# A change to a kernel

A Trainium2 kernel in raw Bass. Each change is traced through the code before it is run; then its result is given, and at the end why.

## The inputs

From the reference program:

~~~python
kernel_name = 'mk_macaron_d1_jaxref_r4_bfeb35'
_drawn_inputs = setup_inputs
def setup_inputs(seed: int=0):
    np.random.seed(seed)
    _w = jnp.asarray
    def _L0_attn_setup():
        import jax, jax.numpy as jnp
        import numpy as np
        B, S, D = (4, 1024, 256)
        H = 16
        HD = D // H
        def feature_map(x):
            return jnp.exp(-jnp.square(x) * 0.5)
        key = jax.random.key(seed)
        ks = jax.random.split(key, 9)
        s = 1.0 / np.sqrt(D)
        return {'x': jax.random.normal(ks[0], (B, S, D), dtype=jnp.float32), 'Wq': jax.random.normal(ks[1], (D, D), dtype=jnp.float32) * s, 'bq': jax.random.normal(ks[2], (D,), dtype=jnp.float32) * s, 'Wk': jax.random.normal(ks[3], (D, D), dtype=jnp.float32) * s, 'bk': jax.random.normal(ks[4], (D,), dtype=jnp.float32) * s, 'Wv': jax.random.normal(ks[5], (D, D), dtype=jnp.float32) * s, 'bv': jax.random.normal(ks[6], (D,), dtype=jnp.float32) * s, 'Wo': jax.random.normal(ks[7], (D, D), dtype=jnp.float32) * s, 'bo': jax.random.normal(ks[8], (D,), dtype=jnp.float32) * s}
    _L0_attn_in = _L0_attn_setup()
    def _L0_ffn_setup():
        import jax, jax.numpy as jnp
        import numpy as np
        CAPACITY_FACTOR = 1.25
        key = jax.random.key(seed)
        k1, k2, k3, k4 = jax.random.split(key, 4)
        B, T, D, F, E = (4, 1024, 256, 1024, 8)
        s = 0.02
        return {'x': jax.random.normal(k1, (B, T, D), dtype=jnp.float32), 'wg': jax.random.normal(k2, (D, E), dtype=jnp.float32) * s, 'W1': jax.random.normal(k3, (E, D, F), dtype=jnp.float32) * s, 'b1': jnp.zeros((E, F), dtype=jnp.float32), 'W2': jax.random.normal(k4, (E, F, D), dtype=jnp.float32) * s, 'b2': jnp.zeros((E, D), dtype=jnp.float32)}
    _L0_ffn_in = _L0_ffn_setup()
    _d = {'L0_attn_x': _L0_attn_in['x'], 'L0_attn_Wq': _L0_attn_in['Wq'], 'L0_attn_bq': _L0_attn_in['bq'], 'L0_attn_Wk': _L0_attn_in['Wk'], 'L0_attn_bk': _L0_attn_in['bk'], 'L0_attn_Wv': _L0_attn_in['Wv'], 'L0_attn_bv': _L0_attn_in['bv'], 'L0_attn_Wo': _L0_attn_in['Wo'], 'L0_attn_bo': _L0_attn_in['bo'], 'L0_ffn_wg': _L0_ffn_in['wg'], 'L0_ffn_W1': _L0_ffn_in['W1'], 'L0_ffn_b1': _L0_ffn_in['b1'], 'L0_ffn_W2': _L0_ffn_in['W2'], 'L0_ffn_b2': _L0_ffn_in['b2']}
    _x0 = _d['L0_attn_x']
    _d['L0_attn_x'] = jax.random.normal(jax.random.fold_in(jax.random.key(seed), 1), (8, 512, 256), dtype=_x0.dtype)
    del _x0
    return _d
def setup_inputs(seed=0):
    import zlib
    import numpy as np
    out = dict(_drawn_inputs(seed))
    spreads = {'L0_ffn_b1': (0.0, 0.8), 'L0_ffn_b2': (0.0, 0.776)}
    factors = {'L0_attn_bq': 5.461,
     'L0_attn_bk': 5.699,
     'L0_attn_bo': 7.665,
     'L0_ffn_wg': 3.876,
     'L0_ffn_W1': 5.173,
     'L0_ffn_W2': 4.786}
    for name, (base, spread) in spreads.items():
        noise = np.random.default_rng([zlib.crc32(name.encode()), seed]).standard_normal(out[name].shape)
        drawn = base * np.exp(spread * noise) if base else spread * noise
        out[name] = jnp.asarray(drawn.astype(out[name].dtype))
    for name, factor in factors.items():
        out[name] = (out[name] * factor).astype(out[name].dtype)
    return out
~~~

## The kernel

This version passes the check below. Parts that the changes do not touch are left out, as marked.

~~~python
from contextlib import ExitStack
import concourse.bass as bass
from concourse import mybir
F32 = mybir.dt.float32
F32R = mybir.dt.float32r
BF16 = mybir.dt.bfloat16
I32 = mybir.dt.int32
U32 = mybir.dt.uint32
ALU = mybir.AluOpType
ACT = mybir.ActivationFunctionType
AX = mybir.AxisListType
P = 128
N, D, E, F = 4096, 256, 8, 1024
HD = 16
KD, FB = D // P, F // P
T = N // P
TC = 4
C = T // TC
CW = TC * P
CAP = int(N / E * 1.25) + 1
SL = CAP + CAP % 2
ST = -(-SL // P)
TAIL = SL - (ST - 1) * P
SURE = ST - 2
GA = 2
GROUPS = ((0, GA * P, 0, GA), (GA * P, SL, GA, ST))
HW = SL - GA * P
MEAN, RSTD, WGT, TOK, ROW = D, D + 1, D + 2, D + 3, D + 4
EPS = 1e-5
FAR = 1.0e6
NH, NRO, NY = 4, 3, ST
ZP = 48
PICK, SLOT = 7, 10
HU = 2 * FB
AHEAD = 4
WARM = 11
IDLE = {0: (7, 7, 4), 1: (0, 7, 4)}
EC = 2
def second(engine, count, unit, x, fs):
    with engine.If(count > SURE * P):
        unit(x, 1, fs, SL)
    with engine.Else():
        unit(x, 1, fs, SURE * P)
class Turn:
    def __init__(self, ffn, i, b):
        self.b = b
        self.e = 2 * i + b
        self.n = i + E // 2 * ffn
        self.g = self.n * 2 + b + EC
def turns(ffn, engine):
    with engine.Fori(0, E // 2 - 1) as i:
        yield Turn(ffn, i, 0), Turn(ffn, i, 1), False
        yield Turn(ffn, i, 1), Turn(ffn, i + 1, 0), False
    i = E // 2 - 1
    yield Turn(ffn, i, 0), Turn(ffn, i, 1), False
    yield Turn(ffn, i, 1), Turn(ffn + 1, 0, 0), True
def macaron(nc, x, w12, b1, b2, wa, bqkv, bo, wg, out):
    with ExitStack() as ctx:
        def sb(name, shape, dt=F32):
            return ctx.enter_context(nc.sbuf_tensor(name, shape, dt))
        def sem(name):
            return ctx.enter_context(nc.semaphore(name))
        slots = nc.dram_tensor("slots", (E * SL, ROW), F32, kind="Internal").ap()
        x1 = nc.dram_tensor("x1", (N, D), F32, kind="Internal").ap()
        bank = [ctx.enter_context(nc.psum_tensor(f"bank{i}", [P, 512], F32)) for i in range(8)]
        xe = sb("xe", [P, T, ROW])
# ... lines 67 to 73 left out
        wgs = sb("wgs", [P, KD, E])
# ... lines 75 to 85 left out
        zero_row = sb("zero_row", [P, ROW])
        nbias = sb("nbias", [P, 2, TC])
# ... lines 88 to 97 left out
        def cut(t, n):
            a = room.get(t.name, 0)
            room[t.name] = a + n
            return t[:, a:a + n]
        arena = sb("arena", [P, 7 * KD * CW])
        za, zr = (cut(arena, TC * D).rearrange("p (t d) -> p t d", t=TC) for _ in range(2))
        zrt, sqq, sqk, vb, ob = (cut(arena, KD * CW).rearrange("p (k n) -> p k n", k=KD) for _ in range(5))
        lent = xe[:].rearrange("p t c -> p (t c)")
        spot = [0]
        def lend(n, inner):
            a = spot[0]
            spot[0] += n * inner
            assert spot[0] <= T * ROW
            return lent[:, a:spot[0]].rearrange("p (b n) -> p b n", b=n)
        xs = lend(2 * ST, ROW).rearrange("p (b t) c -> p b t c", b=2)
        hbuf, zs, b2s, ro, xb = lend(NH, HW), lend(ST - GA, D), lend(2, D), lend(NRO, D), lend(2, D)
        def cut_r(t, a, n):
            return t[:, a:a + n].rearrange("p (k n) -> p k n", k=KD)
        wah, wal = (w[:, 1, :].rearrange("p (k m d) -> p k m d", k=KD, m=4) for w in (w1h, w1l))
        zh = [cut_r(hi_part, b * KD * CW, KD * CW) for b in range(2)]
        zl = [cut_r(lo_part, b * KD * CW, KD * CW) for b in range(2)]
        oh, ol = cut_r(hi_part, 2 * KD * CW, KD * CW), cut_r(lo_part, 2 * KD * CW, KD * CW)
        eh, el = cut_r(hi_part, 3 * KD * CW, KD * CW), cut_r(lo_part, 3 * KD * CW, KD * CW)
        hh = hi_part[:].rearrange("p (f n) -> p f n", f=FB)
        hl = lo_part[:].rearrange("p (f n) -> p f n", f=FB)
        logits = bank[7][:, 0:TC * E].rearrange("p (t e) -> p t e", t=TC)
        ranks_ps = bank[5][:, 0:TC * E].rearrange("p (t e) -> p t e", t=TC)
        total_ps = bank[5][:, TC * E:TC * E + E]
        s_x = [sem(f"s_x{c}") for c in range(C)]
        s_small = sem("s_small")
        s_wa = sem("s_wa")
        s_shape = sem("s_shape")
        s_const = sem("s_const")
        s_conv = sem("s_conv")
        s_zero = sem("s_zero")
        s_init = sem("s_init")
        s_wah, s_wal = sem("s_wah"), sem("s_wal")
        r_st, r_ag, r_ve, r_rs, r_nb, r_z = (sem(f"r_{n}") for n in ("st", "ag", "ve", "rs", "nb", "z"))
        a_st, a_ag, a_ve, a_rs, a_z = (sem(f"a_{n}") for n in ("st", "ag", "ve", "rs", "z"))
        r_t, r_tc, r_lg = sem("r_t"), sem("r_tc"), sem("r_lg")
        rt_pick, rt_slot, rt_exp, rt_cnt, rt_used = (
            sem(f"rt_{n}") for n in ("pick", "slot", "exp", "cnt", "used"))
# ... lines 140 to 155 left out
        out_rows = out.rearrange("(p t) d -> p t d", p=P)
        def after(e, s, n):
            if n > 0:
                e.wait_ge(s, n)
        def credit(e, *sems):
            for s, n in sems:
                e.sem_inc(s, EC * n)
        block = ctx.enter_context(nc.Block())
        @block.sync
        def _(sp):
            def tiles(c):
                return slice(TC * c, TC * c + TC)
            for c in range(C):
                sp.dma_start(xe[:, tiles(c), 0:D], x_rows[:, tiles(c)]).then_inc(s_x[c], 16)
                if c == 0:
                    for dst, src in ((wgs, wg), (bqs, bqkv)):
                        sp.dma_start(dst[:], src).then_inc(s_small, 16)
                    sp.dma_start(bos[:], bo.partition_broadcast(P)[:, 0, :]).then_inc(s_small, 16)
            sp.wait_ge(s_const, 1)
            sp.dma_start(slots.rearrange("(p a) c -> p a c", p=ZP),
                         zero_row[0:ZP, None, :].broadcast_to([ZP, E * SL // ZP, ROW])).then_inc(s_zero, 16)
            def weights1(x):
                sp.wait_ge(e_w1l, KD * x.g)
                sp.dma_start(raw1[:], w12[bass.ds(x.e * P, P), 0:KD * F]).then_inc(e_raw1, 16)
            def weights2(x):
                sp.wait_ge(e_w2l, KD * x.g)
                sp.dma_start(raw2[:], w12[bass.ds(x.e * P, P), KD * F:]).then_inc(e_raw2, 16)
            def rows_of(x):
                sp.wait_ge(e_ro, NY * (x.g - 1))
                for t0, t1, done in ((0, GA, e_xa), (GA, ST - 1, e_xs)):
                    sp.dma_start(xs[:, x.b, t0:t1, :], slots[bass.ds(x.e * SL + t0 * P, (t1 - t0) * P)].rearrange(
                        "(j p) c -> p j c", p=P)).then_inc(done[x.b], 16)
                sp.dma_start(xs[0:TAIL, x.b, ST - 1, :],
                             slots[bass.ds(x.e * SL + (ST - 1) * P, TAIL)]).then_inc(e_xs[x.b], 16)
                sp.dma_start(b1s[:, x.b, :], b1[bass.ds(x.e * P, P)]).then_inc(e_b1[x.b], 16)
                sp.dma_start(b2s[:, x.b, :], b2[bass.ds(x.e, 1)].partition_broadcast(P)[:, 0, :]).then_inc(e_b2[x.b], 16)
            weights1(Turn(0, 0, 0))
            weights2(Turn(0, 0, 0))
            for c in range(C):
                sp.wait_ge(s_x[c], 16)
                sp.dma_start(x1_rows[:, tiles(c)], xe[:, tiles(c), 0:D]).then_inc(s_init, 16)
            for ffn in range(2):
                sp.wait_ge(s_disp, 16 * T * (ffn + 1))
                sp.wait_ge((s_init, s_x2st)[ffn], 16 * C)
                sp.wait_ge(rt_used, 5 * (ffn + 1))
                rows_of(Turn(ffn, 0, 0))
                rows_of(Turn(ffn, 0, 1))
# ... lines 203 to 211 left out
                if ffn == 0:
                    weights1(Turn(1, 0, 0))
                    weights2(Turn(1, 0, 0))
                    sp.wait_ge(e_w1l, KD * (Turn(1, 0, 0).g + 1))
                    sp.dma_start(raw1[:], wa).then_inc(s_wa, 16)
                    for i in range(NRO):
                        sp.wait_ge(e_out[i], 16 * E * (NY // NRO))
                    for c in range(C):
                        sp.dma_start(xe[:, tiles(c), 0:D], x1_rows[:, tiles(c)]).then_inc(s_x[c], 16)
                    sp.wait_ge(s_wal, 1)
                    weights1(Turn(1, 0, 1))
                    for c in range(C):
                        sp.wait_ge(a_x2, 2 * (c + 1))
                        sp.dma_start(out_rows[:, tiles(c)], xe[:, tiles(c), 0:D]).then_inc(s_x2st, 16)
            for i in range(NRO):
                sp.wait_ge(e_out[i], 16 * 2 * E * (NY // NRO))
        @block.gpsimd
        def _(pool):
            g_ = nc.gpsimd
            credit(pool, (e_free, NY))
            g_.memset(zero_row[:], 0.0).then_inc(s_const, 1)
            g_.memset(ident[:], 0.0)
            g_.memset(ones_f[:], 1.0)
# ... lines 235 to 250 left out
            g_.affine_select(out=blk, in_=blk, compare_op=ALU.is_ge, fill=0.0, base=HD - 1,
                             pattern=[[HD, P // HD], [0, HD]], channel_multiplier=-1).then_inc(s_const, 1)
            def rstd(ve, rs, c, n):
                pool.wait_ge(ve, n + 1)
                v = xe[:, TC * c:TC * c + TC, RSTD]
                g_.tensor_tensor(v, v, half[:], ALU.pow).then_inc(rs, 1)
            def dispatch(c, n):
                pool.wait_ge(rt_slot, SLOT * (n + 1))
                if n == 0:
                    pool.wait_ge(s_zero, 16)
                for t in range(TC * c, TC * c + TC):
                    g_.indirect_dma_start(out=slots, out_offset=bass.IndirectOffsetOnAxis(ap=slot_i[:, t:t + 1], axis=0),
                                          in_=xe[:, t, :], in_offset=None, bounds_check=E * SL - 1,
                                          oob_is_err=False).then_inc(s_disp, 16)
            def scattered(y):
                pool.wait_ge(e_out[y % NRO], 16 * (y // NRO + 1))
                pool.sem_inc(e_free, 1)
            def scatter(ffn, y):
                j = y % NY
                rows = P if j < ST - 1 else TAIL
                pool.wait_ge(e_ro, EC * NY + y + 1)
                g_.indirect_dma_start(out=(x1, out)[ffn], out_offset=bass.IndirectOffsetOnAxis(
                    ap=tok_idx[0:rows, y // NY % 2, j:j + 1], axis=0), in_=ro[0:rows, y % NRO, :], in_offset=None,
                    bounds_check=N - 1, oob_is_err=False).then_inc(e_out[y % NRO], 16)
# ... lines 275 to 291 left out
            def add_bo(c):
                pool.wait_ge(a_z, c + 1)
                rows = xe[:, TC * c:TC * c + TC, 0:D]
                g_.tensor_tensor(rows, rows, bos[:].unsqueeze(1).broadcast_to([P, TC, D]), ALU.add).then_inc(a_bo, 1)
            def pair(c, m):
                pool.wait_ge(a_ev, 6 * c + 2 * m + 2)
                g_.tensor_tensor(sqq[:, m, :], sqq[:, m, :], sqk[:, m, :], ALU.add).then_inc(a_pair, 1)
            for s in range(-2, C + 4):
                if 0 <= s + 1 < C:
                    add_bo(s + 1)
                if 0 <= s < C:
                    pair(s, 0)
                if 0 <= s - 3 < C and s >= C:
                    dispatch(s - 3, C + s - 3)
                if 0 <= s < C:
                    pair(s, 1)
                if 0 <= s + 2 < C:
                    rstd(a_ve, a_rs, s + 2, s + 2)
                if 0 <= s - 3 < C and s < C:
                    dispatch(s - 3, C + s - 3)
                if 0 <= s - 1 < C:
                    rstd(r_ve, r_rs, s - 1, C + s - 1)
            results(1)
        @block.scalar
        def _(act):
            s_ = nc.scalar
            def router_copy(c, ffn):
                n = C * ffn + c
                for k in range(KD):
                    act.wait_ge(r_t, KD * n + k + 1)
                    after(act, r_lg, n)
                    s_.copy(zrt[:, k, :], bank[k][:]).then_inc(r_tc, 1)
            def router_exp(n):
                act.wait_ge(rt_pick, PICK * n + 3)
                s_.activation(dlt[:], dlt[:], ACT.Exp).then_inc(rt_exp, 1)
            def router_norm(c, n):
                act.wait_ge(r_nb, n + 1)
                after(act, r_t, KD * n)
                for i in range(TC):
                    t = TC * c + i
                    q = s_.activation(zr[:, i, :], xe[:, t, 0:D], ACT.Identity, bias=nbias[:, n % 2, i:i + 1],
                                      scale=xe[:, t, RSTD:RSTD + 1])
                q.then_inc(r_z, 1)
            def gelu(x, gi, fs, end=GA * P):
                c0, c1, t1 = GROUPS[gi][0], end, GROUPS[gi][3]
                for f in fs:
                    i = FB * gi + f
                    u = HU * x.g + i
                    h = hbuf[:, i % NH, 0:c1 - c0]
                    act.wait_ge(e_l1, u + 1)
                    act.wait_ge(e_hl, u + 1 - NH)
                    s_.activation(h, bank[2 + i % 4][:, 0:c1 - c0], ACT.Gelu, bias=b1s[:, x.b, f:f + 1]).then_inc(e_g, 1)
                    act.wait_ge(e_g, u + 1)
                    act.wait_ge(e_y, SURE * (x.g - 1) + min(t1, SURE))
                    if gi == 1 and f == 0:
                        for q in e_yt:
                            act.wait_ge(q, x.g)
                    s_.copy(hh[:, f, c0:c1], h).then_inc(e_hh, 1)
            def slots_hi(x, gi):
                c0, c1, t0, t1 = GROUPS[gi]
                act.wait_ge(e_tz, ST * x.g + t1)
                act.wait_ge(e_l1, HU * (x.g - 1) + FB * (gi + 1))
                for k in range(KD):
                    s_.copy(zth[:, k, c0:c1], bank[k][:, 0:c1 - c0]).then_inc(e_zh, 1)
            def w1_hi(x, k):
                act.wait_ge(e_raw1, 16 * (x.g - EC + 1))
                act.wait_ge(e_l1, HU * (x.g - 1))
                ks = slice(k * F, (k + 1) * F)
                s_.copy(w1h[:, x.b, ks], raw1[:, ks]).then_inc(e_w1h, 1)
            def w2_hi(x, k):
                act.wait_ge(e_raw2, 16 * (x.g - EC + 1))
                act.wait_ge(e_y, SURE * (x.g - 1))
                if k == 0:
                    for q in e_yt:
                        act.wait_ge(q, x.g - 1)
                ks = slice(k * FB * D // 2, (k + 1) * FB * D // 2)
                s_.copy(w2h[:, x.b, ks], raw2[:, ks]).then_inc(e_w2h, 1)
            credit(act, (e_g, HU), (e_hh, HU), (e_zh, 2 * KD), (e_w1h, KD), (e_w2h, KD))
            act.wait_ge(s_small, 48)
            for c in range(C + 1):
                if c < C:
                    router_norm(c, c)
                if c >= 1:
                    router_exp(c - 1)
                if c < C:
                    router_copy(c, 0)
            for k in range(KD):
                w1_hi(Turn(0, 0, 0), k)
            for k in range(KD):
                w2_hi(Turn(0, 0, 0), k)
            for ffn in range(2):
                first = Turn(ffn, 0, 0)
                s_.activation(spare[:], bqs[:, 0, 0:1], ACT.Gelu)
                act.wait_ge(e_b1[0], 16 * (first.n + 1))
                if ffn == 1:
                    act.wait_ge(a_y, 2 * C)
                slots_hi(first, 0)
                gelu(first, 0, range(0, 3))
                slots_hi(first, 1)
                gelu(first, 0, range(3, 8))
                act.wait_ge(rt_used, 5 * (ffn + 1))
                for x, y, last in turns(ffn, act):
                    split = not (last and ffn == 1)
                    count = act.value_load(filled[0:1, bass.ds(x.e, 1)])
                    if split:
                        w1_hi(y, 0)
                    second(act, count, gelu, x, range(0, 4))
                    if split:
                        w1_hi(y, 1)
                    second(act, count, gelu, x, range(4, 6))
                    if not last:
                        slots_hi(y, 0)
                    if split:
                        w2_hi(y, 0)
                    second(act, count, gelu, x, range(6, 8))
                    if not last:
                        act.wait_ge(e_b1[y.b], 16 * (y.n + 1))
                        gelu(y, 0, range(0, 3))
                    if split:
                        w2_hi(y, 1)
                    if not last:
                        slots_hi(y, 1)
                        gelu(y, 0, range(3, 8))
                if ffn == 1:
                    break
                s_.activation(spare[:], bqs[:, 0, 0:1], ACT.Exp)
                act.wait_ge(s_wa, 16)
                act.wait_ge(e_l1, HU * (E + EC))
                s_.copy(w1h[:, 1, :], raw1[:]).then_inc(s_wah, 1)
                def z_hi(c):
                    for k in range(KD):
                        act.wait_ge(a_t, KD * c + k + 1)
                        after(act, a_qkv, 6 * (c - 1))
                        s_.copy(zh[c % 2][:, k, :], bank[k][:]).then_inc(a_zh, 1)
                def o_hi(c, m):
                    act.wait_ge(a_o, KD * c + m + 1)
                    after(act, a_y, 2 * c)
                    s_.copy(oh[:, m, :], ob[:, m, :]).then_inc(a_oh, 1)
                def squares(c, m, parts=(0, 1)):
                    for i in parts:
                        sq, which = ((sqq, 0), (sqk, 1))[i]
                        u = 6 * c + 2 * m + i
                        act.wait_ge(a_qkv, u + 1)
                        after(act, a_cf, KD * (c - 1) + m + 1)
                        s_.activation(sq[:, m, :], bank[2 + u % 3][:], ACT.Square,
                                      bias=bqs[:, which, m:m + 1]).then_inc(a_ev, 1)
                def head_exp(c, m):
                    act.wait_ge(a_pair, KD * c + m + 1)
                    s_.activation(sqq[:, m, :], sqq[:, m, :], ACT.Exp, scale=-0.5).then_inc(a_exp, 1)
                    act.wait_ge(a_exp, KD * c + m + 1)
                    after(act, a_cf, KD * (c - 1) + m + 1)
                    s_.copy(eh[:, m, :], sqq[:, m, :]).then_inc(a_eh, 1)
                def values(c):
                    for m in range(KD):
                        u = 6 * c + 4 + m
                        act.wait_ge(a_qkv, u + 1)
                        after(act, a_o, KD * c)
                        s_.activation(vb[:, m, :], bank[2 + u % 3][:], ACT.Identity,
                                      bias=bqs[:, 2, m:m + 1]).then_inc(a_ev, 1)
                for s in range(-1, C + 4):
                    now, prev = 0 <= s < C, 0 <= s - 1 < C
# ... lines 453 to 474 left out
        def _(dve):
            v_ = nc.vector
            pieces = lambda a: a.rearrange("p k m d -> p (k m d)")
            def tile_stats(c, n, st, par, i):
                v_.bn_stats(stats[:, par, i, :], xe[:, TC * c + i, 0:D]).then_inc(st, 1)
            def ln_moments(c, n, st, ag, ve, par):
                for i in range(TC):
                    dve.wait_ge(st, TC * n + i + 1)
                    v_.bn_aggr(xe[:, TC * c + i, MEAN:RSTD + 1], stats[:, par, i, :]).then_inc(ag, 1)
                dve.wait_ge(ag, TC * (n + 1))
                v = xe[:, TC * c:TC * c + TC, RSTD]
                v_.tensor_scalar(v, v, EPS, None, ALU.add).then_inc(ve, 1)
            def router_bias(c, n):
                dve.wait_ge(r_rs, n + 1)
                v_.scalar_tensor_tensor(out=nbias[:, n % 2, :], in0=xe[:, TC * c:TC * c + TC, MEAN], scalar=-1.0,
                                        in1=xe[:, TC * c:TC * c + TC, RSTD], op0=ALU.mult,
                                        op1=ALU.mult).then_inc(r_nb, 1)
            def ln_norm(c, n, rs, z, zdone):
                dve.wait_ge(rs, n + 1)
                for i in range(TC):
                    t = TC * c + i
                    q = v_.tensor_scalar(z[:, i, :], xe[:, t, 0:D], xe[:, t, MEAN:MEAN + 1],
                                         xe[:, t, RSTD:RSTD + 1], ALU.subtract, ALU.mult)
                q.then_inc(zdone, 1)
            def pick(n, i):
                if i == 0:
                    dve.wait_ge(r_lg, n + 1)
                    q = v_.tensor_reduce(col[:, 0, :], logits, AX.X, ALU.max)
                else:
                    dve.wait_ge(rt_pick, PICK * n + i)
                if i == 1:
                    q = v_.tensor_tensor(dlt[:], logits, col[:, 0, :].unsqueeze(2).broadcast_to([P, TC, E]),
                                         ALU.subtract)
                elif i == 2:
                    q = v_.scalar_tensor_tensor(out=code[:], in0=dlt[:], scalar=0.0,
                                                in1=first_code[:].unsqueeze(1).broadcast_to([P, TC, E]),
                                                op0=ALU.is_ge, op1=ALU.mult)
                elif i == 3:
                    q = v_.tensor_reduce(col[:, 1, :], code[:], AX.X, ALU.max)
                elif i == 4:
                    q = v_.tensor_tensor(hot[:], code[:], col[:, 1, :].unsqueeze(2).broadcast_to([P, TC, E]),
                                         ALU.is_equal)
                elif i == 5:
                    dve.wait_ge(rt_exp, n + 1)
                    q = v_.tensor_reduce(col[:, 2, :], dlt[:], AX.X, ALU.add)
                elif i == 6:
                    q = v_.reciprocal(col[:, 3, :], col[:, 2, :])
                q.then_inc(rt_pick, 1)
            def slot(c, n, i):
                tiles = slice(TC * c, TC * c + TC)
                if i == 0:
                    dve.wait_ge(rt_pick, PICK * (n + 1))
                    q = v_.tensor_scalar(xe[:, tiles, WGT], col[:, 3, :], 0.5, None, ALU.mult)
                elif i == 1:
                    dve.wait_ge(rt_cnt, n + 1)
                    q = v_.tensor_tensor(ranks[:], ranks_ps, base[:].unsqueeze(1).broadcast_to([P, TC, E]), ALU.add)
                elif i == 2:
                    q = v_.tensor_scalar(col[:, 4, :], col[:, 1, :], -float(SL), float(E * SL - 1), ALU.mult, ALU.add)
                elif i == 3:
                    dve.wait_ge(rt_slot, SLOT * n + 2)
                    q = v_.tensor_tensor(base[:], base[:], total_ps, ALU.add)
                elif i == 4:
                    q = v_.tensor_tensor(ranks[:], ranks[:], hot[:], ALU.mult)
                elif i == 5:
                    dve.wait_ge(rt_slot, SLOT * n + 5)
                    q = v_.tensor_reduce(col[:, 5, :], ranks[:], AX.X, ALU.add)
                elif i == 6:
                    dve.wait_ge(rt_slot, SLOT * n + 6)
                    q = v_.tensor_scalar(col[:, 6, :], col[:, 5, :], float(CAP), FAR, ALU.is_gt, ALU.mult)
                elif i == 7:
                    q = v_.tensor_tensor(col[:, 7, :], col[:, 5, :], col[:, 4, :], ALU.add)
                elif i == 8:
                    dve.wait_ge(rt_slot, SLOT * n + 8)
                    q = v_.tensor_tensor(slot_i[:, tiles], col[:, 7, :], col[:, 6, :], ALU.add)
                elif i == 9:
                    q = v_.tensor_copy(xe[:, tiles, TOK], tok_i[:, tiles])
                q.then_inc(rt_slot, 1)
            def route_end(ffn):
# ... lines 553 to 559 left out
                dve.wait_ge(rt_used, 5 * ffn + 2)
                v_.tensor_scalar(unused[:], unused[:], FAR, None, ALU.mult).then_inc(rt_used, 1)
                v_.tensor_copy(filled[:], col[:].rearrange("p a b -> p (a b)")[:, 0:E]).then_inc(rt_used, 1)
                v_.memset(base[:], 0.0).then_inc(rt_used, 1)
            def w1_lo(x, k):
                dve.wait_ge(e_w1h, KD * x.g + k + 1)
                ks = slice(k * F, (k + 1) * F)
                v_.tensor_tensor(w1l[:, x.b, ks], raw1[:, ks], w1h[:, x.b, ks].bitcast(F32),
                                 ALU.subtract).then_inc(e_w1l, 1)
            def w2_lo(x, k):
                dve.wait_ge(e_w2h, KD * x.g + k + 1)
                ks = slice(k * FB * D // 2, (k + 1) * FB * D // 2)
                v_.tensor_tensor(w2l[:, x.b, ks], raw2[:, ks], w2h[:, x.b, ks].bitcast(F32),
                                 ALU.subtract).then_inc(e_w2l, 1)
            def slots_z(x, gi):
                b, (c0, c1, t0, t1) = x.b, GROUPS[gi]
                if gi == 0:
                    dve.wait_ge(e_xa[b], 16 * (x.n + 1))
                else:
                    dve.wait_ge(e_xs[b], 32 * (x.n + 1))
                dve.wait_ge(e_tz, ST * x.g + t0)
                for j in range(t0, t1):
                    rows = P if j < ST - 1 else TAIL
                    v_.tensor_scalar(zs[0:rows, j - t0, :], xs[0:rows, b, j, 0:D], xs[0:rows, b, j, MEAN:MEAN + 1],
                                     xs[0:rows, b, j, RSTD:RSTD + 1], ALU.subtract, ALU.mult).then_inc(e_z, 1)
            def slots_lo(x, gi):
                c0, c1, t0, t1 = GROUPS[gi]
                for k in range(KD):
                    dve.wait_ge(e_zh, (2 * x.g + gi) * KD + k + 1)
                    v_.tensor_tensor(ztl[:, k, c0:c1], bank[k][:, 0:c1 - c0], zth[:, k, c0:c1].bitcast(F32),
                                     ALU.subtract).then_inc(e_zl, 1)
            def goals(x):
                dve.wait_ge(e_free, NY * (x.g - 1))
                v_.tensor_tensor(tok_idx[:, x.b, 0:ST - 1], xs[:, x.b, 0:ST - 1, TOK],
                                 unused[:, bass.ds(x.e, 1), 0:ST - 1].squeeze(1), ALU.add).then_inc(e_idx, 1)
                v_.tensor_tensor(tok_idx[0:TAIL, x.b, ST - 1:ST], xs[0:TAIL, x.b, ST - 1, TOK:TOK + 1],
                                 unused[0:TAIL, bass.ds(x.e, 1), ST - 1:ST].squeeze(1), ALU.add).then_inc(e_idx, 1)
            def hidden(x, gi, fs, end=GA * P):
                c0, c1, t1 = GROUPS[gi][0], end, GROUPS[gi][3]
                for f in fs:
                    i = FB * gi + f
                    dve.wait_ge(e_hh, HU * x.g + i + 1)
                    v_.tensor_tensor(hl[:, f, c0:c1], hbuf[:, i % NH, 0:c1 - c0], hh[:, f, c0:c1].bitcast(F32),
                                     ALU.subtract).then_inc(e_hl, 1)
            def result(x, j):
                yy = NY * x.g + j
                rows = P if j < ST - 1 else TAIL
                w = xs[0:rows, x.b, j, WGT:WGT + 1]
                if j == 0:
                    dve.wait_ge(e_b2[x.b], 16 * (x.n + 1))
                v_.scalar_tensor_tensor(out=xb[0:rows, j % 2, :], in0=b2s[0:rows, x.b, :], scalar=w,
                                        in1=xs[0:rows, x.b, j, 0:D], op0=ALU.mult, op1=ALU.add).then_inc(e_xb, 1)
                dve.wait_ge(e_xb, yy + 1)
                dve.wait_ge(e_free, yy + 1 - NRO)
                if j < SURE:
                    dve.wait_ge(e_y, SURE * x.g + j + 1)
                else:
                    dve.wait_ge(e_yt[j - SURE], x.g + 1)
                v_.scalar_tensor_tensor(out=ro[0:rows, j % NRO, :], in0=bank[6 + j % 2][0:rows, 0:D], scalar=w,
                                        in1=xb[0:rows, j % 2, :], op0=ALU.mult, op1=ALU.add).then_inc(e_ro, 1)
            def result_tail(x, count, j):
                with dve.If(count > j * P):
                    result(x, j)
                    if j + 1 < ST:
                        result_tail(x, count, j + 1)
                with dve.Else():
                    dve.wait_ge(e_ro, NY * x.g + j)
                    for _ in range(j, ST):
                        dve.sem_inc(e_xb, 1)
                        dve.sem_inc(e_ro, 1)
            credit(dve, (e_w1l, KD), (e_w2l, KD), (e_z, ST), (e_zl, 2 * KD), (e_idx, 2), (e_hl, HU), (e_xb, NY),
                   (e_ro, NY))
            dve.wait_ge(s_const, 2)
            v_.tensor_copy(upto[:], upto_f[:])
            v_.tensor_copy(ones[:], ones_f[:])
            v_.tensor_copy(head_r[:], head_f[:])
            v_.tensor_copy(slot_pos[:], pos_i[:])
            v_.tensor_copy(first_code[:], code_i[:]).then_inc(s_conv, 1)
            dve.wait_ge(s_conv, 1)
            for s in range(-1, C + 2):
                new, old = 0 <= s + 1 < C, 0 <= s - 1 < C
                if new:
                    dve.wait_ge(s_x[s + 1], 16)
                for i in range(4):
                    if new:
                        tile_stats(s + 1, s + 1, r_st, 0, i)
                if new:
                    ln_moments(s + 1, s + 1, r_st, r_ag, r_ve, 0)
                if old:
                    for i in range(PICK):
                        pick(s - 1, i)
                if new:
                    router_bias(s + 1, s + 1)
                if old:
                    for i in range(SLOT):
                        slot(s - 1, s - 1, i)
            for k in range(KD):
                w1_lo(Turn(0, 0, 0), k)
            for k in range(KD):
                w2_lo(Turn(0, 0, 0), k)
            for ffn in range(2):
                route_end(ffn)
                first = Turn(ffn, 0, 0)
                slots_z(first, 0)
                slots_lo(first, 0)
                slots_z(first, 1)
                goals(first)
                hidden(first, 0, range(0, 3))
                slots_lo(first, 1)
                hidden(first, 0, range(3, 8))
                dve.wait_ge(rt_used, 5 * (ffn + 1))
                for x, y, last in turns(ffn, dve):
                    split = not (last and ffn == 1)
                    count = dve.value_load(filled[0:1, bass.ds(x.e, 1)])
                    second(dve, count, hidden, x, range(0, 4))
                    if not last:
                        slots_z(y, 0)
                    if split:
                        w1_lo(y, 0)
                    result(x, 0)
                    second(dve, count, hidden, x, range(4, 6))
                    if not last:
                        slots_lo(y, 0)
                    if split:
                        w1_lo(y, 1)
                    result(x, 1)
                    second(dve, count, hidden, x, range(6, 8))
                    if not last:
                        slots_z(y, 1)
                    if split:
                        w2_lo(y, 0)
                    if not last:
                        hidden(y, 0, range(0, 3))
                    result(x, 2)
                    if split:
                        w2_lo(y, 1)
                    if not last:
                        slots_lo(y, 1)
                        hidden(y, 0, range(3, 6))
                    result(x, 3)
                    if not last:
                        hidden(y, 0, range(6, 8))
                        goals(y)
                    result_tail(x, count, SURE)
                if ffn == 1:
                    break
                dve.wait_ge(s_wah, 1)
                v_.tensor_tensor(w1l[:, 1, :], raw1[:], w1h[:, 1, :].bitcast(F32), ALU.subtract).then_inc(s_wal, 1)
                def z_lo(c):
                    for m in range(KD):
                        dve.wait_ge(a_zh, KD * c + m + 1)
                        v_.tensor_tensor(zl[c % 2][:, m, :], bank[m][:], zh[c % 2][:, m, :].bitcast(F32),
                                         ALU.subtract).then_inc(a_zl, 1)
                def weigh(c, m):
                    dve.wait_ge(a_cf, KD * c + m + 1)
                    dve.wait_ge(a_ev, 6 * c + 5 + m)
                    after(dve, a_ol, KD * (c - 1) + m + 1)
                    after(dve, a_oh, KD * (c - 1) + m + 1)
                    v_.tensor_tensor(ob[:, m, :], bank[5][:], vb[:, m, :], ALU.mult).then_inc(a_o, 1)
                def e_lo(c, m):
                    dve.wait_ge(a_eh, KD * c + m + 1)
                    v_.tensor_tensor(el[:, m, :], sqq[:, m, :], eh[:, m, :].bitcast(F32),
                                     ALU.subtract).then_inc(a_el, 1)
                def o_lo(c, m):
                    dve.wait_ge(a_oh, KD * c + m + 1)
                    v_.tensor_tensor(ol[:, m, :], ob[:, m, :], oh[:, m, :].bitcast(F32),
                                     ALU.subtract).then_inc(a_ol, 1)
                def add_y(c, h):
                    dve.wait_ge(a_bo, c + 1)
                    h += 2 * c
                    dve.wait_ge(a_y, h + 1)
                    xt = xe[:, 2 * h:2 * h + 2, 0:D]
                    v_.tensor_tensor(xt, bank[6][:].rearrange("p (t d) -> p t d", t=2), xt,
                                     ALU.add).then_inc(a_x2, 1)
                for s in range(-2, C + 4):
# ... lines 735 to 737 left out
                    def a_stats(i):
                        if new:
                            tile_stats(s + 2, s + 2, a_st, 1, i)
                    if new:
                        dve.wait_ge(s_x[s + 2], 32)
                    if prev:
                        e_lo(s - 1, 1)
# ... lines 745 to 778 left out
                    for h in range(2):
                        if prev:
                            add_y(s - 1, h)
                            dve.wait_ge(a_x2, 2 * (s - 1) + h + 1)
                            for i in range(2):
                                tile_stats(s - 1, C + s - 1, r_st, 0, 2 * h + i)
                        if new and h == 0:
                            after(dve, a_t, KD * (s + 2))
                            ln_norm(s + 2, s + 2, a_rs, za, a_z)
                    if prev:
                        ln_moments(s - 1, C + s - 1, r_st, r_ag, r_ve, 0)
                        router_bias(s - 1, C + s - 1)
        @block.tensor
        def _(pe):
            t_ = nc.tensor
            def three(o, ah, al, bh, bl, first, last):
                t_.matmul(o, ah, bh, start=first, stop=False)
                t_.matmul(o, ah, bl, start=False, stop=False)
                return t_.matmul(o, al, bh, start=False, stop=last)
            def across(o, a, rows):
                return t_.transpose(o, a, ident[0:rows, 0:rows])
            def turn(c, n, z, zdone, done):
                pe.wait_ge(zdone, n + 1)
                for k in range(KD):
                    for i in range(TC):
                        q = across(bank[k][:, i * P:(i + 1) * P], z[:, i, k * P:(k + 1) * P], P)
                    q.then_inc(done, 1)
            def router_logits(n):
                pe.wait_ge(r_tc, KD * (n + 1))
                after(pe, rt_pick, PICK * (n - 1) + 2)
                for i in range(TC):
                    for k in range(KD):
                        q = t_.matmul(logits[:, i, :], zrt[:, k, i * P:(i + 1) * P], wgs[:, k, :],
                                      start=(k == 0), stop=(k == KD - 1))
                q.then_inc(r_lg, 1)
            def counts(n):
                pe.wait_ge(rt_pick, PICK * n + 5)
                after(pe, rt_slot, SLOT * n)
                h = hot[:].rearrange("p t e -> p (t e)")
                w = TC * E
                t_.matmul(bank[5][:, 0:w], upto[:], h, start=True, stop=False)
                for i in range(1, TC):
                    t_.matmul(bank[5][:, E * i:w], ones[:], h[:, 0:w - E * i], start=False, stop=(i == TC - 1))
                for i in range(TC):
                    q = t_.matmul(total_ps, ones[:], h[:, E * i:E * (i + 1)], start=(i == 0), stop=(i == TC - 1))
                q.then_inc(rt_cnt, 1)
            def slots_t(x, gi, used=ST):
                c0, c1, t0, t1 = GROUPS[gi]
                pe.wait_ge(e_zl, KD * (2 * x.g + gi))
                for j in range(t0, min(t1, used)):
                    rows = P if j < ST - 1 else TAIL
                    if j < ST - 1:
                        pe.wait_ge(e_z, ST * x.g + j + (2 if j == ST - 2 else 1))
                    for k in range(KD):
                        q = across(bank[k][:, (j - t0) * P:(j - t0) * P + rows],
                                   zs[0:rows, j - t0, k * P:(k + 1) * P], rows)
                    q.then_inc(e_tz, 1 if j + 1 < min(t1, used) else t1 - j)
            def layer1(x, gi, fs, end=GA * P):
                c0, c1, t1 = GROUPS[gi][0], end, GROUPS[gi][3]
# ... lines 838 to 849 left out
            def warm_up(n, b):
                for _ in range(n):
                    t_.matmul(bank[b][:], w1h[:, 0, 0:P], w1h[:, 0, 0:512], start=True, stop=True)
            def layer2(x, j):
                gi = 0 if j < GA else 1
                yy = NY * x.g + j
                rows = P if j < ST - 1 else TAIL
                pe.wait_ge(e_hl, HU * x.g + FB * (gi + 1))
                pe.wait_ge(e_w2l, KD * (x.g + 1))
                pe.wait_ge(e_ro, yy - 1)
                o = bank[6 + j % 2][0:rows, 0:D]
                wh, wl = (w[:, x.b, :].rearrange("p (f d) -> p f d", f=FB) for w in (w2h, w2l))
                for f in range(FB):
                    ns = slice(j * P, j * P + rows)
                    q = three(o, hh[:, f, ns], hl[:, f, ns], wh[:, f, :], wl[:, f, :], f == 0, f == FB - 1)
                q.then_inc(e_y if j < SURE else e_yt[j - SURE], 1)
            def layer2_tail(x, count, j):
                with pe.If(count > j * P):
                    layer2(x, j)
                    if j + 1 < ST:
                        layer2_tail(x, count, j + 1)
                with pe.Else():
                    for q in e_yt[j - SURE:]:
                        pe.sem_inc(q, 1)
            credit(pe, (e_tz, ST), (e_l1, HU), (e_y, SURE), (e_yt[0], 1), (e_yt[1], 1))
            pe.wait_ge(s_const, 2)
            pe.wait_ge(s_small, 48)
            pe.wait_ge(s_conv, 1)
            for s in range(C + 1):
                if s < C:
                    after(pe, r_tc, KD * s)
                    turn(s, s, zr, r_z, r_t)
                if s >= 1:
                    counts(s - 1)
                if s < C:
                    router_logits(s)
            for ffn in range(2):
                first = Turn(ffn, 0, 0)
                pe.wait_ge(e_w1l, KD * (first.g + 1))
                pe.wait_ge(s_disp, 16 * T * (ffn + 1))
                warm_up(WARM, 7)
                slots_t(first, 0)
                layer1(first, 0, range(0, 3))
                slots_t(first, 1)
                layer1(first, 0, range(3, 8))
                pe.wait_ge(rt_used, 5 * (ffn + 1))
                for x, y, last in turns(ffn, pe):
                    count = pe.value_load(filled[0:1, bass.ds(x.e, 1)]) if x.b == 0 else following
                    second(pe, count, layer1, x, range(0, 4))
                    layer2(x, 0)
                    second(pe, count, layer1, x, range(4, 6))
                    if last:
                        second(pe, count, layer1, x, range(6, 8))
                        layer2(x, 1)
                    else:
                        slots_t(y, 0)
                        layer2(x, 1)
                        second(pe, count, layer1, x, range(6, 8))
                        following = pe.value_load(filled[0:1, bass.ds(y.e, 1)])
                    if not last:
                        layer1(y, 0, range(0, 3))
                    layer2(x, 2)
# ... lines 912 to 934 left out
                def coeff(c, m):
                    pe.wait_ge(a_el, KD * c + m + 1)
                    after(pe, a_o, KD * c + m)
                    if m == 0 and c >= 3:
                        pe.wait_ge(rt_slot, SLOT * (C + c - 2))
                    t_.matmul(bank[5][:], head_r[:], eh[:, m, :], start=True, stop=False)
                    t_.matmul(bank[5][:], head_r[:], el[:, m, :], start=False, stop=True).then_inc(a_cf, 1)
                def project(c, h):
                    pe.wait_ge(a_ol, KD * (c + 1))
                    after(pe, a_x2, 2 * c + h)
                    for i in range(2 * h, 2 * h + 2):
                        for k in range(KD):
                            ns = slice(i * P, (i + 1) * P)
                            q = three(bank[6][:, (i % 2) * D:(i % 2) * D + D], oh[:, k, ns], ol[:, k, ns],
                                      wah[:, k, 3, :], wal[:, k, 3, :], k == 0, k == KD - 1)
                    q.then_inc(a_y, 1)
                pe.wait_ge(e_w1l, KD * (Turn(1, 0, 0).g + 1))
                pe.wait_ge(s_x[0], 32)
                warm_up(WARM, 7)
                for s in range(-1, C + 4):
# ... lines 955 to 990 left out
_OUT = (8, 512, 256)
def kernel(L0_attn_x, L0_attn_Wq, L0_attn_bq, L0_attn_Wk, L0_attn_bk, L0_attn_Wv, L0_attn_bv, L0_attn_Wo,
# ... lines 993 to 1011 left out
    args = [nc.dram_tensor(n, v.shape, mybir.dt.from_np(v.dtype), kind="ExternalInput").ap()
            for n, v in arrays.items()]
    out = nc.dram_tensor("out", (N, D), F32, kind="ExternalOutput").ap()
# ... lines 1015 to 1018 left out
~~~

## The check

Each version is built for the chip and then run in the instruction-level simulator with its race detector on. The run must end, and the outputs must be finite and agree with the reference within bounds. A version can fail by a data race, a semaphore race, a deadlock, NaN or inf, wrong values, a read of memory that it has not written, or a refusal by the build. The simulator fills memory that was never written with NaN and refuses most reads of bytes that still belong to an earlier tile.

## Change 1, to the kernel above

~~~diff
--- before.py
+++ after.py
@@ -32,6 +32,7 @@
 ZP = 48
 PICK, SLOT = 7, 10
 HU = 2 * FB
+ZEROED = 3
 AHEAD = 4
 WARM = 11
 IDLE = {0: (7, 7, 4), 1: (0, 7, 4)}
@@ -114,6 +115,8 @@
         def cut_r(t, a, n):
             return t[:, a:a + n].rearrange("p (k n) -> p k n", k=KD)
         wah, wal = (w[:, 1, :].rearrange("p (k m d) -> p k m d", k=KD, m=4) for w in (w1h, w1l))
+        z_of = [lambda c: (zr, za)[c % 2], lambda c: zr]
+        zt_of = [lambda c: (zrt, sqq)[c % 2], lambda c: zrt]
         zh = [cut_r(hi_part, b * KD * CW, KD * CW) for b in range(2)]
         zl = [cut_r(lo_part, b * KD * CW, KD * CW) for b in range(2)]
         oh, ol = cut_r(hi_part, 2 * KD * CW, KD * CW), cut_r(lo_part, 2 * KD * CW, KD * CW)
@@ -171,9 +174,10 @@
                     for dst, src in ((wgs, wg), (bqs, bqkv)):
                         sp.dma_start(dst[:], src).then_inc(s_small, 16)
                     sp.dma_start(bos[:], bo.partition_broadcast(P)[:, 0, :]).then_inc(s_small, 16)
-            sp.wait_ge(s_const, 1)
-            sp.dma_start(slots.rearrange("(p a) c -> p a c", p=ZP),
-                         zero_row[0:ZP, None, :].broadcast_to([ZP, E * SL // ZP, ROW])).then_inc(s_zero, 16)
+                if c == ZEROED:
+                    sp.wait_ge(s_const, 1)
+                    sp.dma_start(slots.rearrange("(p a) c -> p a c", p=ZP),
+                                 zero_row[0:ZP, None, :].broadcast_to([ZP, E * SL // ZP, ROW])).then_inc(s_zero, 16)
             def weights1(x):
                 sp.wait_ge(e_w1l, KD * x.g)
                 sp.dma_start(raw1[:], w12[bass.ds(x.e * P, P), 0:KD * F]).then_inc(e_raw1, 16)
@@ -319,17 +323,18 @@
                 n = C * ffn + c
                 for k in range(KD):
                     act.wait_ge(r_t, KD * n + k + 1)
-                    after(act, r_lg, n)
-                    s_.copy(zrt[:, k, :], bank[k][:]).then_inc(r_tc, 1)
+                    after(act, r_lg, n - 1 if ffn == 0 else n)
+                    s_.copy(zt_of[ffn](c)[:, k, :], bank[k][:]).then_inc(r_tc, 1)
             def router_exp(n):
                 act.wait_ge(rt_pick, PICK * n + 3)
                 s_.activation(dlt[:], dlt[:], ACT.Exp).then_inc(rt_exp, 1)
             def router_norm(c, n):
                 act.wait_ge(r_nb, n + 1)
-                after(act, r_t, KD * n)
+                z = z_of[n // C](c)
+                after(act, r_t, KD * (n - 1 if n < C else n))
                 for i in range(TC):
                     t = TC * c + i
-                    q = s_.activation(zr[:, i, :], xe[:, t, 0:D], ACT.Identity, bias=nbias[:, n % 2, i:i + 1],
+                    q = s_.activation(z[:, i, :], xe[:, t, 0:D], ACT.Identity, bias=nbias[:, n % 2, i:i + 1],
                                       scale=xe[:, t, RSTD:RSTD + 1])
                 q.then_inc(r_z, 1)
             def gelu(x, gi, fs, end=GA * P):
@@ -368,13 +373,14 @@
                 s_.copy(w2h[:, x.b, ks], raw2[:, ks]).then_inc(e_w2h, 1)
             credit(act, (e_g, HU), (e_hh, HU), (e_zh, 2 * KD), (e_w1h, KD), (e_w2h, KD))
             act.wait_ge(s_small, 48)
+            router_norm(0, 0)
             for c in range(C + 1):
                 if c < C:
-                    router_norm(c, c)
+                    router_copy(c, 0)
+                if c + 1 < C:
+                    router_norm(c + 1, c + 1)
                 if c >= 1:
                     router_exp(c - 1)
-                if c < C:
-                    router_copy(c, 0)
             for k in range(KD):
                 w1_hi(Turn(0, 0, 0), k)
             for k in range(KD):
@@ -393,17 +399,23 @@
                 for x, y, last in turns(ffn, act):
                     split = not (last and ffn == 1)
                     count = act.value_load(filled[0:1, bass.ds(x.e, 1)])
-                    if split:
+                    if split and not last:
                         w1_hi(y, 0)
                     second(act, count, gelu, x, range(0, 4))
-                    if split:
+                    if split and not last:
                         w1_hi(y, 1)
                     second(act, count, gelu, x, range(4, 6))
-                    if not last:
+                    if last:
+                        second(act, count, gelu, x, range(6, 8))
+                    else:
                         slots_hi(y, 0)
+                    if split and last:
+                        w1_hi(y, 0)
+                        w1_hi(y, 1)
                     if split:
                         w2_hi(y, 0)
-                    second(act, count, gelu, x, range(6, 8))
+                    if not last:
+                        second(act, count, gelu, x, range(6, 8))
                     if not last:
                         act.wait_ge(e_b1[y.b], 16 * (y.n + 1))
                         gelu(y, 0, range(0, 3))
@@ -636,21 +648,17 @@
             v_.tensor_copy(slot_pos[:], pos_i[:])
             v_.tensor_copy(first_code[:], code_i[:]).then_inc(s_conv, 1)
             dve.wait_ge(s_conv, 1)
-            for s in range(-1, C + 2):
-                new, old = 0 <= s + 1 < C, 0 <= s - 1 < C
-                if new:
-                    dve.wait_ge(s_x[s + 1], 16)
-                for i in range(4):
-                    if new:
-                        tile_stats(s + 1, s + 1, r_st, 0, i)
-                if new:
-                    ln_moments(s + 1, s + 1, r_st, r_ag, r_ve, 0)
-                if old:
+            for s in range(-2, C + 1):
+                if 0 <= s + 1 < C:
+                    router_bias(s + 1, s + 1)
+                if s + 2 < C:
+                    dve.wait_ge(s_x[s + 2], 16)
+                    for i in range(TC):
+                        tile_stats(s + 2, s + 2, r_st, 0, i)
+                    ln_moments(s + 2, s + 2, r_st, r_ag, r_ve, 0)
+                if s >= 1:
                     for i in range(PICK):
                         pick(s - 1, i)
-                if new:
-                    router_bias(s + 1, s + 1)
-                if old:
                     for i in range(SLOT):
                         slot(s - 1, s - 1, i)
             for k in range(KD):
@@ -672,19 +680,24 @@
                     split = not (last and ffn == 1)
                     count = dve.value_load(filled[0:1, bass.ds(x.e, 1)])
                     second(dve, count, hidden, x, range(0, 4))
-                    if not last:
+                    if last:
+                        result(x, 0)
+                        second(dve, count, hidden, x, range(4, 6))
+                        second(dve, count, hidden, x, range(6, 8))
+                        if split:
+                            w1_lo(y, 0)
+                        result(x, 1)
+                        if split:
+                            w1_lo(y, 1)
+                    else:
                         slots_z(y, 0)
-                    if split:
                         w1_lo(y, 0)
-                    result(x, 0)
-                    second(dve, count, hidden, x, range(4, 6))
-                    if not last:
+                        result(x, 0)
+                        second(dve, count, hidden, x, range(4, 6))
                         slots_lo(y, 0)
-                    if split:
                         w1_lo(y, 1)
-                    result(x, 1)
-                    second(dve, count, hidden, x, range(6, 8))
-                    if not last:
+                        result(x, 1)
+                        second(dve, count, hidden, x, range(6, 8))
                         slots_z(y, 1)
                     if split:
                         w2_lo(y, 0)
@@ -806,9 +819,10 @@
             def router_logits(n):
                 pe.wait_ge(r_tc, KD * (n + 1))
                 after(pe, rt_pick, PICK * (n - 1) + 2)
+                zt = zt_of[n // C](n % C)
                 for i in range(TC):
                     for k in range(KD):
-                        q = t_.matmul(logits[:, i, :], zrt[:, k, i * P:(i + 1) * P], wgs[:, k, :],
+                        q = t_.matmul(logits[:, i, :], zt[:, k, i * P:(i + 1) * P], wgs[:, k, :],
                                       start=(k == 0), stop=(k == KD - 1))
                 q.then_inc(r_lg, 1)
             def counts(n):
@@ -878,11 +892,13 @@
             for s in range(C + 1):
                 if s < C:
                     after(pe, r_tc, KD * s)
-                    turn(s, s, zr, r_z, r_t)
+                    turn(s, s, z_of[0](s), r_z, r_t)
+                if 2 <= s < C:
+                    counts(s - 2)
                 if s >= 1:
-                    counts(s - 1)
-                if s < C:
-                    router_logits(s)
+                    router_logits(s - 1)
+            counts(C - 2)
+            counts(C - 1)
             for ffn in range(2):
                 first = Turn(ffn, 0, 0)
                 pe.wait_ge(e_w1l, KD * (first.g + 1))
~~~

### Trace

1. The diff, hunk by hunk, with T = 32, TC = 4, C = 8, KD = 2.
 - `ZEROED = 3`: a constant.
 - `z_of`, `zt_of`: FFN 0 alternates `zr`/`za` and `zrt`/`sqq`; FFN 1 keeps `zr`, `zrt`.
 - SP: the zeroing DMA (`s_const`, `s_zero`) goes after x load 3.
 - ACT `router_copy`, `router_norm`: waits on `r_lg` and `r_t` loosened by one in FFN 0.
 - ACT prologue: norm(0), then copy(c), norm(c+1), exp(c-1).
 - ACT turns: on `last`, gelu 6..8 precedes the weight splits.
 - DVE prologue: s from -2; bias(s+1), stats(s+2), pick(s-1), slot(s-1). Touches `nbias`, `stats`, `r_nb`.
 - DVE turns: on `last`, `hidden` 6..8 precedes `w1_lo` and result 1.
 - PE `router_logits`: reads `zt`.
 - PE prologue: turn(s), counts(s-2), logits(s-1), then counts(6), counts(7).

2. Zeroing DMA. `if c == ZEROED:` is true once, as C = 8. `s_const` reaches 1 from the pool memset, which is preceded only by a credit. Dispatch 0 still has `pool.wait_ge(s_zero, 16)`. The scatters therefore come after the zeroing.

3. Views. All four buffers are separate F32 `cut`s of `arena` with matching shapes: `za` like `zr`, `sqq` like `zrt`. `za` is next written by `ln_norm`, and `sqq` by `squares`, both in the attention. The operands stay F32 in SBUF for both transpose and matmul.

4. Can norm(n) overwrite a z that is still being read? norm(2) writes `zr`, last read by turn(0); the wait is `r_t` >= 2*(2-1) = 2, which is turn(0) complete. norm(7) writes `za` and waits for 12, turn(5) complete. norm at n = 8 waits for 16. Each wait matches the reuse distance.

5. The same question for `zt`: copy(2) writes `zrt`, read by logits(0); `after(act, r_lg, 1)` covers it. copy(7) waits for `r_lg` >= 6, which is logits(5), the last reader of `sqq`. Banks 0 and 1: turn(s) waits for `r_tc` >= 2s, so copy(s-1) has read them.

6. Does the rotated prologue deadlock? PE: turn(0); turn(1), logits(0); turn(2), counts(0), logits(1). DVE at s=1: bias(2), stats(3), pick(0), slot(0). pick(0) step 5 needs exp(0), which ACT issues after copy(1) and norm(2); norm(2) needs bias(2), already issued. slot(0) needs counts(0), behind turn(2), which needs norm(2) and copy(1). No cycle there.
 Middle: turn(5) needs norm(5), hence bias(5) at DVE s=4, before slot(3), which needs counts(3), after turn(5). Consistent.
 End: PE s=8 runs logits(7) after `rt_pick` >= 44, given by pick(6) at DVE s=7; counts(6) then releases slot(6), and pick(7) at s=8 releases counts(7). The prologue drains on the printed queues. The pool's FFN 0 order is left out.

7. `hot`, `dlt`, `logits`. pick(n) step 4 rewrites `hot` only after slot(n-1) has waited for `rt_cnt` >= n. `dlt` is rewritten at step 1 of pick(n), after pick(n-1) step 5 waited for exp(n-1). logits(n) waits until pick(n-1) step 1 has finished with bank 7. These stay ordered.

8. `nbias` is `[P, 2, TC]`, indexed `n % 2`, so bias(n) rewrites what norm(n-2) reads. Is norm(n-2) finished before bias(n)? `router_bias` itself waits only for `r_rs` >= n+1, from pool `rstd`, which waits for `r_ve`, from DVE. No ACT event is in that chain.
 Before the change, bias(s+1) followed pick(s-1), whose `r_lg` >= s implied logits(s-1), copy(s-1), turn(s-1) and norm(s-1). The removed order carried this protection.

9. Middle trip of the new order: bias(5) at s=4 follows pick(2) from s=3. pick(2) step 5 waits for `rt_exp` >= 3; ACT issues exp(2) after copy(3), which waited for `r_t` of turn(3), which waited for `r_z` >= 4, so norm(3) is done. bias(5) is protected through `exp`, and so is every n from 3 up.

10. First trips. DVE runs s=-2: stats(0); s=-1: bias(0), stats(1); s=0: bias(1), stats(2), no pick because `if s >= 1:` is false; s=1: bias(2) first, pick(0) afterwards. bias(2) writes `nbias[:, 0, :]`, which norm(0) reads as `bias=nbias[:, n % 2, i:i + 1]`.
 Up to bias(2), DVE has waited only on `s_const`, `s_conv`, `s_x[0..2]`, `r_st`, `r_ag` and `r_rs` 1 to 3. SP feeds `s_x` behind nothing but x loads; `r_rs` comes from the pool.

11. Could the left-out pool loop supply the edge? `rstd` takes only `r_ve`. The pool's visible route to ACT progress is `dispatch`, which needs `rt_slot` >= 10 at n=0, that is slot(0). In the passing code slot(0) came after bias(2) on DVE, so a dispatch(0) ahead of rstd(2) would already have hung it. The printed lines thus leave norm(0)'s read and bias(2)'s write unordered. ACT may even still be held at `act.wait_ge(s_small, 48)` while DVE proceeds. The Trainium skill's overview states that engines run in parallel and synchronize only through semaphores, so likely timing is no order.

12. Remaining: `stats[:, 0]` is rewritten by tile_stats(s+2) after the previous `ln_moments` waited on `r_ag` for its `bn_aggr`s. `RSTD` columns are per chunk.

13. Last turn, x = Turn(0,3,1) with g = 9, y.g = 10. PE already issued layer1 6..8 before layer2(x,1), so ACT's gelu 6..8 and DVE's `hidden` 6..8 now follow that order. `w1_lo(y,0)` follows `hidden` on DVE, and ACT needs only `e_hl` from `hidden` to reach `w1_hi`. result(x,0) still precedes result(x,1), so `e_ro` keeps its order. For ffn 1, `split` is false and the weight steps drop out. `layer1` is partly left out; no fault shows here.

14. Weighing: waits, counts and reuse of the new z buffers hold, and no cycle appears. The one fault is bias(2) on VectorE against norm(0) on ScalarE over `nbias[:, 0, :]`, unordered on every schedule even where timing gives the right value. The race detector should report a data race in the prologue.

Verdict before the run: it fails with a data race (chance of passing: 10 in 100).

### Result

The version failed with a data race.

~~~text
RaceCondition: Single-core race (core 0)
WRITE(nbias) without proper synchronization with prior op READ(nbias) which is Activation instruction #1, but this WRITE is only synchronized with Activation instructions through #0.
Prior Instruction I-1329 : ACT Activation wait:S[r_nb]>=1 out=[dt.float32@arena_set+1024:[[7168, 128], [1, 256]]] in=[dt.float32@xe_set:[[8320, 128], [1, 256]], dt.float32@nbias_set:[[8, 128], [1, 1]], dt.float32@xe_set+257:[[8320, 128], [1, 1]], 0] func=ActivationFunctionType.Identity 
Current Instruction I-3966 : DVE TensorScalarPtr wait:S[r_rs]>=3 out=[dt.float32@nbias_set:[[8, 128], [1, 4]]] in=[dt.float32@xe_set+2336:[[8320, 128], [260, 4]], -1, dt.float32@xe_set+2337:[[8320, 128], [260, 4]]] op0=AluOpType.mult reverse0=False op1=AluOpType.mult reverse1=False apply_transpose=False is_tensor_scalar_addr=False is_scalar_tensor_tensor=True is_tensor_tensor_scan=False negate_second_output=False  update:S[r_nb]++1
~~~

## Trying a fix

Steps 8 and 10 found it: I-3966 (`r_rs` >= 3) is bias(2), and I-1329 (`r_nb` >= 1) is norm(0), sharing `nbias` half 0. bias(n) needs norm(n-2), so `r_z` >= n-1; with n = s+1, that is s.

~~~diff
--- before.py
+++ after.py
@@ -651,4 +651,5 @@
             for s in range(-2, C + 1):
                 if 0 <= s + 1 < C:
+                    after(dve, r_z, s)
                     router_bias(s + 1, s + 1)
                 if s + 2 < C:
~~~

At s = 1 the wait is `r_z` >= 1, raised by the last activation of norm(0), so bias(2) follows all four reads. The new risk is a cycle: norm(n-2) needs turn(n-4), copy(n-3) and exp(n-5), and VectorE has already passed pick(n-3) by bias(n), so none appears. The attention's biases keep their order. A second fault in left-out lines or the reordered last turn remains possible. Chance of passing: 85 in 100.

The patched version passed the check.

The passing run confirms that `r_z` >= 1 ahead of bias(2) closes the race without a deadlock; it was not run on a chip. The patch cures the fault and keeps every hunk of the change. For n from 3 up the wait repeats what `exp` already orders. It gives up VectorE running past bias(2) before norm(0) ends. A wait inside `router_bias` would cover the attention's calls too, but was not run.

## Why change 1 failed

The deciding rule is from the code and the message: a double-buffered half may be rewritten only when its reader of two trips earlier is ordered before the write, for instance by a wait on that reader or through a chain of other waits.

Before the change, pick(0) came ahead of bias(2), and its wait on `r_lg` carried that order through logits(0), copy(0), turn(0) and norm(0). On a chip without it, chunk 0 could be normalised with chunk 2's bias if ScalarE lags.

The trace in hindsight. One clause of step 10 is false: SP issues the three `s_small` loads, too, ahead of x loads 1 and 2. They carry no wait, so the step's conclusion stands. Steps 8 to 10 decided the case.

Step 11 rested partly on left-out Pool lines; its argument that dispatch(0) cannot precede rstd(2), since slot(0) followed bias(2) in the passing code, is sound, and the result settles the doubt. Step 6 left the Pool order open and step 13 rested partly on the left-out part of `layer1`. The patched version ran to the end with the rotated prologue, the alternating buffers of steps 4 and 5 and the last-turn order of step 13 all in place, which agrees with those steps but tests none of them alone.

To carry over. When a software-pipelined loop is rotated so that a producer runs further ahead, check for each double-buffered slot which wait proves the reader of two trips earlier done, and rerun the first trips, where the steady-state edge may not exist yet.
